# A change to a kernel

A Trainium2 kernel in raw Bass. Each change is traced through the code before it is run; then its result is given, and at the end why.

## The inputs

The reference program's inputs, by name, type and shape:

~~~text
dense_ctx: float32 [512, 16]
ids: int32 [512, 39]
tbl_0: float32 [125000, 16]
tbl_1: float32 [125000, 16]
tbl_2: float32 [1250, 16]
tbl_3: float32 [1250, 16]
tbl_4: float32 [12500, 16]
tbl_5: float32 [1000, 16]
tbl_6: float32 [1250, 16]
tbl_7: float32 [125000, 16]
tbl_8: float32 [1000, 16]
tbl_9: float32 [1000, 16]
tbl_10: float32 [1000, 16]
tbl_11: float32 [1250, 16]
tbl_12: float32 [1250, 16]
tbl_13: float32 [1250, 16]
tbl_14: float32 [1250, 16]
tbl_15: float32 [1250, 16]
tbl_16: float32 [12500, 16]
tbl_17: float32 [1000, 16]
tbl_18: float32 [12500, 16]
tbl_19: float32 [1000, 16]
tbl_20: float32 [1250, 16]
tbl_21: float32 [125000, 16]
tbl_22: float32 [125000, 16]
tbl_23: float32 [125000, 16]
tbl_24: float32 [1250, 16]
tbl_25: float32 [125000, 16]
tbl_26: float32 [125000, 16]
tbl_27: float32 [1000, 16]
tbl_28: float32 [125000, 16]
tbl_29: float32 [12500, 16]
tbl_30: float32 [12500, 16]
tbl_31: float32 [1000, 16]
tbl_32: float32 [1250, 16]
tbl_33: float32 [12500, 16]
tbl_34: float32 [12500, 16]
tbl_35: float32 [125000, 16]
tbl_36: float32 [1250, 16]
tbl_37: float32 [125000, 16]
tbl_38: float32 [1250, 16]
W_top1: float32 [400, 512]
b_top1: float32 [512]
W_top2: float32 [512, 256]
b_top2: float32 [256]
W_top3: float32 [256, 1]
L0_rec_W0: float32 [128, 1521]
L0_rec_b0: float32 [128]
L0_rec_W1: float32 [128, 4992]
L0_rec_b1: float32 [128]
L0_rec_W2: float32 [128, 4992]
L0_rec_b2: float32 [128]
~~~

## The kernel

This version passes the check below. Parts that the changes do not touch are left out, as marked.

~~~python
from contextlib import ExitStack
import concourse.bass as bass
from concourse import mybir
F32 = mybir.dt.float32
F32R = mybir.dt.float32r
I32 = mybir.dt.int32
ALU = mybir.AluOpType
ACT = mybir.ActivationFunctionType
AX = mybir.AxisListType
P = 128
BATCH, FIELDS, DIM, HID = 512, 39, 16, 128
CTX = 16
TOP1, TOP2 = 512, 256
TILE_B = P // DIM
TILES = 4
GROUP_B = TILE_B * TILES
GROUP_N = P * TILES
GROUPS = BATCH // GROUP_B
NT = GROUPS * TILES
QUARTERS = P // GROUP_B
PER_Q = -(-FIELDS // QUARTERS)
SHORT_Q = FIELDS - PER_Q * (QUARTERS - 1)
COLS = QUARTERS * PER_Q
REPS, CHUNKS = 3, 7
ROWS = REPS * FIELDS
LAST_ROWS = 2 * FIELDS
HALF = (FIELDS - 1) // 2
BANK_F = 4
BANKS = -(-FIELDS // BANK_F)
LAST_F = FIELDS - BANK_F * (BANKS - 1)
GRAM = FIELDS + 1
ACT_BANKS = (1, 2, 4, 5, 7, 8, 9)
DVE_BANKS = (0, 3, 6)
N_ACT, N_DVE = len(ACT_BANKS), len(DVE_BANKS)
ACT_RING, DVE_RING = 4, 2
RING = ACT_RING + DVE_RING
N_ACC = 2
BEGINS = DVE_BANKS[0:N_ACC]
PARTS = N_ACC * BANK_F + 1
DVE_ORDER = (("sum before", 8), ("scale", 0), ("sum before", 9), ("scale", 3), ("sum", 1), ("sum", 2),
             ("sum", 4), ("fold before", 0), ("scale", 6), ("sum", 5), ("sum", 7), ("sum", 6))
SEAM_ORDER = tuple(x for x in DVE_ORDER if x[0] != "fold before") + (("fold before", 0),)
SUM_ORDER = (1, 2, 4, 5, 7, 6, 8, 9)
N_SUM = len(SUM_ORDER)
GRAM_AT = 3
GRAM_COPY_AT = 4
GATHERS_OF_TILE = (2, 4, 4, 0)
LAYER0_SLOTS = ((0, GRAM_AT), (0, 9), (1, 4), (1, 8), (2, 4), (2, 9), (3, 4))
HIGH_SLOT = (3, 4)
FIRST_LAYER0_SLOTS = ((1, 8), (2, 0), (2, 2), (2, 5), (2, 8), (3, 1), (3, 4))
SECOND_LAYER0_SLOTS = ((0, 9), (1, 4), (1, 8), (2, 2), (2, 6), (2, 9), (3, 4))
FIRST_DIMS_SLOT = (1, 4)
NEXT_DIMS = 3
AGAIN_Q = 2
ROWS_D = FIELDS + AGAIN_Q * PER_Q
STORES = QUARTERS + AGAIN_Q
# ... lines 57 to 59 left out
LOW_AT = 4
Z0_TILE = 1
DIMS_SLOT = (0, 2)
Z0_HIGH_SLOT = (2, 7)
WARM = 24
DIMS_TURN = 7
EARLY = 4
THREE = (4, 5)
TWICE = (4,)
STACKED = CHUNKS - 1
SPLIT = THREE + (STACKED,)
ACT_HIGH = {5: (1, 7), 6: (1, 9)}
FIRST_SPLIT = 2
PLAIN = 8
SPLIT_RING = 4
CTX_AT = (0, 32, 64)
CTX_ROWS = CTX_AT[2] + CTX
H1_AT, H2_AT = 0, TOP1 // P
CTX_TURN_SLOT, CTX_COPY_SLOT = (1, 1), (1, 2)
def fields_of(m):
    return BANK_F if m < BANKS - 1 else LAST_F
def tower(nc, dense_ctx, ids, table, bases, W_top1, b_top1, W_top2, b_top2, W_top3,
          W0, b0, W1, b1, W2, b2, out):
    ctx = ExitStack()
    with ctx:
        def sb(name, shape, dt=F32):
            return ctx.enter_context(nc.sbuf_tensor(name, shape, dt))
        def pb(name):
            return ctx.enter_context(nc.psum_tensor(name, [P, 512], F32))
        def sem(name):
            return ctx.enter_context(nc.semaphore(name))
# ... lines 91 to 105 left out
        w0t = sb("w0t", [ROWS, CHUNKS, HID])
        w1h = sb("w1h", [P, FIELDS * HID], F32R)
        w1l = sb("w1l", [P, FIELDS * HID], F32R)
        w2t = sb("w2t", [P, FIELDS, HID])
        b1c = sb("b1c", [P, HID])
        acc = [sb(f"acc{u}", [P, HID, PARTS]) for u in range(2)]
        x2 = [sb(f"x2_{u}", [P, HID]) for u in range(2)]
        bdiag = [sb(f"bdiag{u}", [P, TILE_B, GRAM]) for u in range(2)]
        spare = [sb(f"spare{i}", [P, BATCH], F32R) for i in range(8)]
        ctx_wide = sb("ctx_wide", [P, TOP1], F32R)
        ctx_tall = sb("ctx_tall", [P, BATCH], F32R)
        gram = sb("gram", [P, GRAM, BATCH])
        z0 = sb("z0", [P, BATCH])
        x1s = sb("x1s", [P, GROUP_B, DIM])
        b0c = sb("b0c", [P, 1])
        b2c = sb("b2c", [P, 1])
        b2s = sb("b2s", [P, 1])
        wt3 = sb("wt3", [P, TOP2 // P])
        bt1 = sb("bt1", [P, TOP1 // P])
        bt2 = sb("bt2", [P, TOP2 // P])
        dctx = sb("dctx", [P, BATCH // P, CTX_ROWS])
        yrow = x0r[0:1, :]
        flat = gram[:, :, :].rearrange("p c b -> p (c b)")
        w1raw = flat[:, 0:FIELDS * HID]
        w0raw = flat[:, 10240:10240 + FIELDS * FIELDS]
        w0sym = flat[:, 12288:12288 + CHUNKS * ROWS]
        pairs = late[0:ROWS, :].rearrange("p (c n) -> p c n", c=CHUNKS)
        wt1 = late[:, 0:3 * TOP1].rearrange("p (c n) -> p c n", c=3)
        wt2 = late[:, 3 * TOP1:3 * TOP1 + TOP1 // P * TOP2].rearrange("p (c n) -> p c n", n=TOP2)
        wt1c = late[0:CTX_ROWS, 5 * GROUP_N:6 * GROUP_N]
        wt1h, wt1l = spare[0:3], spare[3:6]
        z1_at, z2_at = (slice(k * BATCH, (k + 1) * BATCH) for k in range(SPLIT_RING - 2, SPLIT_RING))
        zh = [spare[6][:, :], w1h[:, z1_at], w1h[:, z2_at]]
        zl = [spare[7][:, :], w1l[:, z1_at], w1l[:, z2_at]]
        h1 = [gram[:, H1_AT + c, :] for c in range(TOP1 // P)]
        h2 = [gram[:, H2_AT + c, :] for c in range(TOP2 // P)]
        ctx_w = ctx_wide[0:CTX_ROWS, :]
        ctx_x = ctx_tall[0:CTX_ROWS, :]
        w0h = ctx_wide[:, :].rearrange("p (i h) -> p i h", h=HID)
        w0l = ctx_tall[:, :].rearrange("p (i h) -> p i h", h=HID)
        pair_h = [spare[2 * i] for i in range(len(SPLIT))]
        pair_l = [spare[2 * i + 1] for i in range(len(SPLIT))]
        low_tmp = pair_l[-1]
        shifted = [flat[:, 13312 + i * TILES * ROWS:13312 + (i + 1) * TILES * ROWS].rearrange("p (t r) -> p t r", t=TILES)
                   for i in range(4)]
        w2h, w2l = w1h, w1l
        gram_h = [b[:, :] for b in x1h] + [w1h[:, i * BATCH:(i + 1) * BATCH] for i in range(SPLIT_RING - 2)]
        gram_l = [b[:, :] for b in x1l] + [w1l[:, i * BATCH:(i + 1) * BATCH] for i in range(SPLIT_RING - 2)]
        x0d = nc.dram_tensor("x0_scratch", [2, ROWS_D, GROUP_N], F32, kind="Internal").ap()
        yb = [pb(f"yb{i}") for i in range(RING)]
        ya, yd = yb[0:ACT_RING], yb[ACT_RING:RING]
        p0 = pb("p0")
        pq = pb("pq")
        ids_in = sem("ids_in")
        ids_rest = sem("ids_rest")
        idx_ready = sem("idx_ready")
        gathered = [sem(f"gathered{u}") for u in range(2)]
        embq_ready = sem("embq_ready")
        embt_in = sem("embt_in")
        w0_in = sem("w0_in")
        w1_in = sem("w1_in")
        w2_in = [sem(f"w2_in{h}") for h in range(len(W2_PIECES) - 1)]
        w2_turned = sem("w2_turned")
        w2_back = sem("w2_back")
        shifted_ready = sem("shifted_ready")
        shifted_turned = sem("shifted_turned")
        small_in = sem("small_in")
        b1_in = sem("b1_in")
        dense_in = sem("dense_in")
        consts = sem("consts")
        w0_sym = sem("w0_sym")
# ... lines 177 to 193 left out
        w0_stacked = sem("w0_stacked")
        pair_high = sem("pair_high")
        pair_high_by_pool = sem("pair_high_by_pool")
        pair_low = sem("pair_low")
        pair_stacked = sem("pair_stacked")
        x1h_ready = sem("x1h_ready")
        x1l_ready = sem("x1l_ready")
        z0_ready = sem("z0_ready")
        bank_ready = sem("bank_ready")
        act_scaled = sem("act_scaled")
        dve_scaled = sem("dve_scaled")
        summed = sem("summed")
        x2_ready = sem("x2_ready")
        bdiag_ready = sem("bdiag_ready")
        gram_done = sem("gram_done")
        gram_copied = sem("gram_copied")
        w2_high = sem("w2_high")
        w2_low = sem("w2_low")
        gram_high = sem("gram_high")
        gram_low = sem("gram_low")
        gram_used = sem("gram_used")
        z2_done = sem("z2_done")
        late_clear = sem("late_clear")
        dense_split = sem("dense_split")
        ctx_in = sem("ctx_in")
        ctx_turned = sem("ctx_turned")
        ctx_high = sem("ctx_high")
        ctx_low = sem("ctx_low")
        z0_part = sem("z0_part")
        z_high = sem("z_high")
        z_low = sem("z_low")
        z1_low = sem("z1_low")
        z2_low = sem("z2_low")
        bias_ready = sem("bias_ready")
        h1_done = sem("h1_done")
        h1_ready = sem("h1_ready")
        h2_done = sem("h2_done")
        h2_ready = sem("h2_ready")
        y_done = sem("y_done")
        y_ready = sem("y_ready")
        y_out = sem("y_out")
        def y_bank(t, m):
            if m in ACT_BANKS:
                return ya[(t * N_ACT + ACT_BANKS.index(m)) % ACT_RING]
            return yd[(t * N_DVE + DVE_BANKS.index(m)) % DVE_RING]
        def sums_by(T, m):
            return T * N_SUM + SUM_ORDER.index(m) + 1
        ACT_SPLIT = tuple(c for c in SPLIT if c in ACT_HIGH)
        POOL_SPLIT = tuple(c for c in SPLIT if c not in ACT_HIGH)
        def highs(g, c):
            by = ACT_SPLIT if c in ACT_SPLIT else POOL_SPLIT
            return (g - FIRST_SPLIT) * len(by) + by.index(c) + 1
        def lows(g, c):
            return (g - FIRST_SPLIT) * len(SPLIT) + SPLIT.index(c) + 1
        def at_least(T, n):
            return not isinstance(T, int) or T >= n
        W_BANKS = -(-FIELDS // 4)
        W0_BANKS = -(-CHUNKS // 4)
        TURNS = W0_BANKS + W_BANKS + W2_FIRST
        def w2_columns(b0, b1):
            return slice(4 * b0 * HID, min(4 * b1, FIELDS) * HID)
        def w2_piece(b):
            return sum(b >= cut for cut in W2_PIECES[1:])
        def w2_before(T, m):
            return sum(slot < (T, m) for slot in W2_SLOTS)
        def split_weights(b):
            j = PLAIN + 4 * b
            return j * HID, min(j + 4, FIELDS) * HID
        W2_SPLITS = -(-(FIELDS - PLAIN) // 4)
        w2flat = w2t[:, :, :].rearrange("p j h -> p (j h)")
        def samples(eng, g, u, quarters):
            for h in quarters:
                eng.dma_start(embt[u * GROUP_B:(u + 1) * GROUP_B, :, h * PER_Q:(h + 1) * PER_Q],
                              embq[u][h * GROUP_B:(h + 1) * GROUP_B, :, :]).then_inc(embt_in, 16)
        def columns(eng, dst, u, done, tiles):
            for t in tiles:
                b = u * GROUP_B + t * TILE_B
                eng.dma_start(dst[:, t, :], embt[b:b + TILE_B, :, :]).then_inc(done, 16)
        block = ctx.enter_context(nc.Block())
        @block.sync
        def _(sp):
# ... lines 275 to 279 left out
            sp.dma_start(w2flat[:, w], W2[:, w]).then_inc(w2_in[0], 16)
            with nc.allow_non_contiguous_dma(reason="a few bias columns"):
                sp.dma_start(wt3[:, :], W_top3.rearrange("(c p) n -> p (c n)", p=P)).then_inc(small_in, 16)
                sp.dma_start(bt1[:, :], b_top1.rearrange("(c p) -> p c", p=P)).then_inc(small_in, 16)
                sp.dma_start(bt2[:, :], b_top2.rearrange("(c p) -> p c", p=P)).then_inc(small_in, 16)
            def store_rows(g, u):
                if at_least(g, 3):
                    sp.wait_ge(pairs_ready, (g - 1) * CHUNKS)
                    sp.sem_inc(sp_waited, 1)
                for k in range(STORES):
                    q = k % QUARTERS
                    n = PER_Q if q < QUARTERS - 1 else SHORT_Q
                    row = q * PER_Q + k // QUARTERS * FIELDS
                    first = x0d[u, row:row + n, :]
                    dst = bass.AP(first.tensor, first.offset, [[DIM, GROUP_B], [GROUP_N, n], [1, DIM]])
                    sp.dma_start(dst, emb[u][q * GROUP_B:(q + 1) * GROUP_B, 0:n, :]).then_inc(x0d_out, 16)
            def load_rows(g, u):
                sp.wait_ge(x0d_out, g * (16 * STORES))
                sp.sem_inc(sp_waited, 1)
                sp.wait_ge(pairs_ready, g * CHUNKS)
                first = x0d[u, 0:FIELDS, :]
                sp.dma_start(x0r[0:ROWS, :], bass.AP(first.tensor, first.offset, [[0, REPS], [GROUP_N, FIELDS], [1, GROUP_N]])
                             ).then_inc(x0r_in, 16)
            def stack_pairs(g):
                i = SPLIT.index(STACKED)
                sp.wait_ge(pair_low, lows(g, STACKED))
                sp.dma_start(pair_h[i][LAST_ROWS:ROWS, :].bitcast(F32), pair_h[i][0:FIELDS, :].bitcast(F32)).then_inc(pair_stacked, 16)
                sp.dma_start(pair_l[i][LAST_ROWS:ROWS, :].bitcast(F32), pair_h[i][FIELDS:LAST_ROWS, :].bitcast(F32)).then_inc(pair_stacked, 16)
            def stack_weights():
                i = SPLIT.index(STACKED)
                sp.wait_ge(w0_low, len(SPLIT))
                sp.dma_start(w0h[LAST_ROWS:ROWS, i, :].bitcast(F32), low_tmp[0:FIELDS, 0:HID].bitcast(F32)).then_inc(w0_stacked, 16)
                sp.dma_start(w0l[LAST_ROWS:ROWS, i, :].bitcast(F32), low_tmp[FIELDS:LAST_ROWS, 0:HID].bitcast(F32)).then_inc(w0_stacked, 16)
            def load_rolled(g, u):
                for h, (c0, c1) in enumerate(((0, EARLY), (EARLY, CHUNKS))):
                    if h == 1 and at_least(g, FIRST_SPLIT + 1):
                        stack_pairs(g - 1)
                    sp.wait_ge(l0_done if h == 1 else l0_early, g)
                    for q in range(REPS):
                        n = c1 - c0 - (1 if q == REPS - 1 and c1 == CHUNKS else 0)
                        first = x0d[u, c0 + CHUNKS * q:c0 + CHUNKS * q + FIELDS, :]
                        row = first.ap[0][0]
                        src = bass.AP(first.tensor, first.offset, [[row, FIELDS], [row, n], [1, GROUP_N]])
                        sp.dma_start(pairs[q * FIELDS:(q + 1) * FIELDS, c0:c0 + n, :], src).then_inc(rolled_in[h], 16)
            def load_w2(h):
                w = w2_columns(W2_PIECES[h], W2_PIECES[h + 1])
                sp.dma_start(w2flat[:, w], W2[:, w]).then_inc(w2_in[h], 16)
            def prepare(g, u):
                sp.wait_ge(embq_ready, g + 1)
                samples(sp, g, u, range(QUARTERS))
                store_rows(g, u)
                load_rows(g, u)
                load_rolled(g, u)
# ... lines 333 to 368 left out
            sp.wait_ge(l0_done, GROUPS)
            sp.dma_start(wt1, W_top1[0:3 * P, :].rearrange("(c p) n -> p c n", p=P)).then_inc(dense_in, 16)
            sp.wait_ge(late_clear, 1)
            for at in CTX_AT:
                sp.dma_start(wt1c[at:at + CTX, :], W_top1[3 * P:3 * P + CTX, :]).then_inc(dense_in, 16)
            sp.dma_start(wt2, W_top2.rearrange("(c p) n -> p c n", p=P)).then_inc(dense_in, 16)
            sp.wait_ge(y_ready, 1)
            sp.dma_start(out.rearrange("b n -> n b"), yrow).then_inc(y_out, 16)
            sp.wait_ge(y_out, 16)
        @block.gpsimd
        def _(pool):
            def rows_of(g, u):
                pool.tensor_tensor(idx[u][:, 0:SHORT_Q], ids_all[:, g, 0:SHORT_Q] if isinstance(g, int) else
                                   ids_all[:, bass.ds(g, 1), 0:SHORT_Q].rearrange("p g i -> p (g i)"),
                                   base[:, 0:SHORT_Q], ALU.add).then_inc(idx_ready, 1)
                n = (QUARTERS - 1) * GROUP_B
                pool.tensor_tensor(idx[u][0:n, SHORT_Q:PER_Q], ids_all[0:n, g, SHORT_Q:PER_Q] if isinstance(g, int) else
                                   ids_all[0:n, bass.ds(g, 1), SHORT_Q:PER_Q].rearrange("p g i -> p (g i)"),
                                   base[0:n, SHORT_Q:PER_Q], ALU.add).then_inc(idx_ready, 1)
            def gather(u, i):
                n = P if i < SHORT_Q else (QUARTERS - 1) * GROUP_B
                pool.indirect_dma_start(emb[u][0:n, i, :], None, table[:, :],
                                        bass.IndirectOffsetOnAxis(idx[u][0:n, i:i + 1], 0)).then_inc(gathered[u], 16)
# ... lines 392 to 426 left out
            def spread(g, t, u):
                T = g * TILES + t
                if t == 0:
                    pool.wait_ge(x0t_in[u], (g + 2 - u) * (8 * TILES))
                if at_least(T, 2):
                    pool.wait_ge(gram_done, T - 1)
                pool.tensor_tensor(bdiag[t % 2][:, :, 0:FIELDS],
                                   mask[:, :, None].to_broadcast([P, TILE_B, FIELDS]),
                                   x0t[u][:, t, None, 0:FIELDS].to_broadcast([P, TILE_B, FIELDS]),
                                   ALU.mult).then_inc(bdiag_ready, 1)
            def sum_dims(g, u):
                steps = DIM.bit_length() - 1
                pool.wait_ge(x1l_ready, g + 1)
                pool.tensor_tensor(x1s[:, :, :], x1h[u][:, :].bitcast(F32).rearrange("p (b d) -> p b d", d=DIM),
                                   x1l[u][:, :].bitcast(F32).rearrange("p (b d) -> p b d", d=DIM), ALU.add).then_inc(z0_part, 1)
                for k in range(1, steps):
                    n = DIM >> k
                    pool.wait_ge(z0_part, g * steps + k)
                    pool.tensor_tensor(x1s[:, :, 0:n], x1s[:, :, 0:n], x1s[:, :, n:2 * n], ALU.add).then_inc(z0_part, 1)
                pool.wait_ge(z0_part, (g + 1) * steps)
                pool.tensor_tensor(z0[:, bass.ds(g * GROUP_B, GROUP_B)], x1s[:, :, 0], x1s[:, :, 1], ALU.add).then_inc(z0_ready, 1)
            def pair_chunk(g, c):
                rows = ROWS if c < CHUNKS - 1 else LAST_ROWS
                if c == 0:
                    pool.wait_ge(x0r_in, g * 16)
                if c in (0, EARLY):
                    pool.wait_ge(rolled_in[c // EARLY], g * (16 * REPS))
                if c in TWICE and at_least(g, FIRST_SPLIT):
                    pool.tensor_tensor(pair_h[SPLIT.index(c)][0:rows, :], pairs[0:rows, c, :], x0r[0:rows, :],
                                       ALU.mult).then_inc(pair_high_by_pool, 1)
                    pool.wait_ge(pair_high_by_pool, highs(g, c))
                pool.tensor_tensor(pairs[0:rows, c, :], pairs[0:rows, c, :], x0r[0:rows, :],
                                   ALU.mult).then_inc(pairs_ready, 1)
            def low_weights():
                for i, c in enumerate(SPLIT):
                    rows = ROWS if c < CHUNKS - 1 else LAST_ROWS
                    dst = w0l[0:rows, i, :] if c != STACKED else low_tmp[0:rows, 0:HID]
                    pool.wait_ge(w0_high, i + 1)
                    pool.tensor_tensor(dst, w0t[0:rows, c, :], w0h[0:rows, i, :].bitcast(F32), ALU.subtract).then_inc(w0_low, 1)
            def low_pairs(g, c):
                if not at_least(g, FIRST_SPLIT):
                    return
                rows = ROWS if c < CHUNKS - 1 else LAST_ROWS
                h, l = pair_h[SPLIT.index(c)], pair_l[SPLIT.index(c)]
                if c in TWICE:
                    pool.wait_ge(pairs_ready, g * CHUNKS + c + 1)
                else:
                    pool.wait_ge(pair_high, highs(g, c))
                pool.tensor_tensor(l[0:rows, :], pairs[0:rows, c, :], h[0:rows, :].bitcast(F32),
                                   ALU.subtract).then_inc(pair_low, 1)
            def period(g, u, after):
                todo = list(range(PER_Q)) if after > 2 else []
# ... lines 479 to 514 left out
            def split_dense(t):
                if t == 0:
                    pool.wait_ge(dense_in, 16 * 5)
                    for c in range(3):
                        pool.tensor_copy(wt1h[c][:, :], wt1[:, c, :]).then_inc(dense_split, 1)
                if t == 1:
                    pool.wait_ge(dense_split, 3)
                    for c in range(3):
                        pool.tensor_tensor(wt1l[c][:, :], wt1[:, c, :], wt1h[c][:, :].bitcast(F32),
                                           ALU.subtract).then_inc(dense_split, 1)
                if t == 2:
                    low = slice(CTX_AT[2], CTX_AT[2] + CTX)
                    pool.wait_ge(late_clear, 1)
                    pool.tensor_copy(ctx_w[:, :], wt1c).then_inc(dense_split, 1)
                    pool.wait_ge(dense_split, 7)
                    pool.tensor_tensor(ctx_w[low, :], wt1c[low, :], ctx_w[low, :].bitcast(F32), ALU.subtract).then_inc(dense_split, 1)
                    pool.wait_ge(dense_split, 8)
            for t in range(TILES):
# ... lines 533 to 536 left out
            pool.wait_ge(z_high, 1)
            pool.tensor_tensor(zl[0], z0[:, :], zh[0].bitcast(F32), ALU.subtract).then_inc(z_low, 1)
        @block.scalar
        def _(act):
            act.dma_start(base[:, :], bases).then_inc(ids_in, 16)
            act.wait_ge(ids_in, 16 * 2)
            with nc.allow_non_contiguous_dma(reason="a few bias columns"):
                act.dma_start(b0c[:, :], b0.rearrange("(p n) -> p n", n=1)).then_inc(small_in, 16)
                act.dma_start(b2c[:, :], b2.rearrange("(p n) -> p n", n=1)).then_inc(small_in, 16)
            act.dma_start(b1c[:, :], b1.rearrange("(a h) -> a h", a=1).to_broadcast([P, HID])).then_inc(b1_in, 16)
            def copy_weights(n):
                act.wait_ge(w_turned, n + 1)
                if n < W0_BANKS:
                    for i in range(4 * n, min(4 * n + 4, CHUNKS)):
                        rows = ROWS if i < CHUNKS - 1 else LAST_ROWS
                        op = act.activation(w0t[0:rows, i, :], yb[n % RING][0:rows, (i % 4) * HID:(i % 4 + 1) * HID], ACT.Copy)
                    op.then_inc(w_hi, 1)
                else:
                    j = 4 * (n - W0_BANKS)
                    w = min(4, FIELDS - j) * HID
                    act.activation(w1h[:, j * HID:j * HID + w], yb[n % RING][:, 0:w], ACT.Copy).then_inc(w_hi, 1)
            def copy_fields():
                act.wait_ge(x0_turned, 1)
                act.activation(x0r[:, :], pq[0:ROWS, :], ACT.Copy).then_inc(x0r_ready, 1)
            def dims_outside(g, half_g, u):
                act.wait_ge(gathered[u], (half_g + 1) * (16 * PER_Q))
                if at_least(g, 2):
                    act.wait_ge(embt_in, (g - 1) * (16 * QUARTERS))
                act.activation(embq[u][:, :, :], emb[u][:, :, :].rearrange("p i d -> p d i"),
                               ACT.Copy).then_inc(embq_ready, 1)
            def three_times():
                act.wait_ge(x0a_in, 16 * TILES)
                act.activation(x0t3[:, :, :].rearrange("p t (r j) -> p t r j", r=REPS),
                               x0a[:, :, None, 0:FIELDS].to_broadcast([P, TILES, REPS, FIELDS]),
                               ACT.Copy).then_inc(x0t3_ready, 1)
            def shift_fields(c):
                reps = REPS if c < CHUNKS - 1 else REPS - 1
                first = x0t3[:, :, c:c + FIELDS]
                rows, tiles, cols = first.ap
                if c == 0:
                    act.wait_ge(x0t3_ready, 1)
                if c >= len(shifted):
                    act.wait_ge(shifted_turned, c - len(shifted) + 1)
                act.activation(shifted[c % len(shifted)][:, :, 0:reps * FIELDS].rearrange("p t (r j) -> p t r j", r=reps),
                               bass.AP(first.tensor, first.offset, [rows, tiles, [CHUNKS, reps], cols]),
                               ACT.Copy).then_inc(shifted_ready, 1)
            def copy_w2(b):
                w = w2_columns(b, b + 1)
                act.wait_ge(w2_turned, b - W2_FIRST + 1)
                act.activation(w2flat[:, w], pq[:, 0:w.stop - w.start], ACT.Copy).then_inc(w2_back, 1)
            def high_part(g, u):
                act.wait_ge(l0_done, g + 1)
                if at_least(g, 2):
                    act.wait_ge(bank_ready, (g - 1) * (TILES * BANKS))
                act.activation(x1h[u][:, :], p0[:, :], ACT.Identity, bias=b0c[:, :]).then_inc(x1h_ready, 1)
            def copy_gram(T):
                act.wait_ge(gram_done, T + 1)
                act.activation(gram[:, :, bass.ds(T * TILE_B, TILE_B)],
                               pq[:, 0:TILE_B * GRAM].rearrange("p (b c) -> p c b", c=GRAM),
                               ACT.Copy).then_inc(gram_copied, 1)
            def high_weights():
                for i, c in enumerate(SPLIT):
                    rows = ROWS if c < CHUNKS - 1 else LAST_ROWS
                    op = act.activation(w0h[0:rows, i, :], w0t[0:rows, c, :], ACT.Copy)
                    if c == STACKED:
                        op = act.activation(w0l[0:rows, i, :], w0t[0:rows, c, :], ACT.Copy)
                    op.then_inc(w0_high, 1)
            def high_pairs(g, c):
                rows = ROWS if c < CHUNKS - 1 else LAST_ROWS
                act.wait_ge(pairs_ready, g * CHUNKS + c + 1)
                act.activation(pair_h[SPLIT.index(c)][0:rows, :], pairs[0:rows, c, :], ACT.Copy).then_inc(pair_high, 1)
            def scale(g, t, u, m):
                T = g * TILES + t
                if t == 0 and m == ACT_BANKS[0]:
                    act.wait_ge(x0t_in[u], (g + 2 - u) * (8 * TILES))
                act.wait_ge(bank_ready, T * BANKS + m + 1)
                y = y_bank(t, m)
                for i in range(fields_of(m)):
                    j = BANK_F * m + i
                    part = y[:, i * HID:(i + 1) * HID]
                    op = act.activation(part, part, ACT.Copy, scale=x0t[u][:, t, j:j + 1])
                op.then_inc(act_scaled, 1)
            def period(g, half_g, u, more):
                for t in range(TILES):
                    T = g * TILES + t
                    for m in range(BANKS):
# ... lines 623 to 635 left out
                        if more == 0 and (t, m) == CTX_COPY_SLOT:
                            act.wait_ge(ctx_turned, 1)
                            act.activation(ctx_x[:, :], p0[0:CTX_ROWS, :], ACT.Copy).then_inc(ctx_high, 1)
                        if more == 0 and (t, m) == Z0_HIGH_SLOT:
                            act.wait_ge(z0_ready, GROUPS)
                            act.activation(zh[0], z0[:, :], ACT.Copy).then_inc(z_high, 1)
                        if m == GRAM_COPY_AT and at_least(T, 2):
                            copy_gram(T - 2)
# ... lines 644 to 660 left out
            act.wait_ge(small_in, 16 * 5)
            act.activation(b2s[:, :], b2c[:, :], ACT.Copy, scale=float(DIM)).then_inc(bias_ready, 1)
            act.wait_ge(b1_in, 16)
            for u in range(2):
                act.activation(acc[u][:, :, PARTS - 1], b1c[:, :], ACT.Copy).then_inc(bias_ready, 1)
            high_weights()
            high_part(0, 0)
            period(0, 0, 0, 2)
            period(1, 0, 1, 2)
            for it in range(1, GROUPS // 2 - 1):
                period(it * 2, it, 0, 2)
                period(it * 2 + 1, it, 1, 2)
            period(GROUPS - 2, GROUPS // 2 - 1, 0, 1)
            period(GROUPS - 1, GROUPS // 2 - 1, 1, 0)
            def w2_high_part(b):
                lo, hi = split_weights(b)
                if b == 0:
                    act.wait_ge(bank_ready, NT * BANKS)
                act.activation(w2h[:, lo:hi], w2flat[:, lo:hi], ACT.Copy).then_inc(w2_high, 1)
            def gram_high_part(i):
                r = i % SPLIT_RING
                if i == 0:
                    act.wait_ge(gram_copied, NT)
                if i >= SPLIT_RING:
                    act.wait_ge(gram_used, i - SPLIT_RING + 1)
                act.activation(gram_h[r], gram[:, PLAIN + i, :], ACT.Copy).then_inc(gram_high, 1)
            copy_gram(NT - 2)
            for b in range(W2_SPLITS // 2):
                w2_high_part(b)
            copy_gram(NT - 1)
            for i in range(FIELDS - PLAIN):
                gram_high_part(i)
                if 1 <= i <= W2_SPLITS - W2_SPLITS // 2:
                    w2_high_part(W2_SPLITS // 2 + i - 1)
                if i == 2 * SPLIT_RING:
                    act.activation(zh[1], gram[:, FIELDS, :], ACT.Copy).then_inc(z_high, 1)
            act.wait_ge(z2_done, 1)
            act.activation(zh[2], p0[:, :], ACT.Identity, bias=b2s[:, :]).then_inc(z_high, 1)
            for c in range(TOP1 // P):
                act.wait_ge(h1_done, c + 1)
                act.activation(h1[c], yb[c][:, :], ACT.Relu, bias=bt1[:, c:c + 1]).then_inc(h1_ready, 1)
            for c in range(TOP2 // P):
                act.wait_ge(h2_done, c + 1)
                act.activation(h2[c], yd[c][:, :], ACT.Relu, bias=bt2[:, c:c + 1]).then_inc(h2_ready, 1)
            act.wait_ge(y_done, 1)
            act.activation(yrow, p0[0:1, :], ACT.Copy).then_inc(y_ready, 1)
        @block.vector
        def _(dve):
            dve.wait_ge(w0_in, 16)
            step = FIELDS + 1
            def cut(at, n):
                return w0raw[:, at:at + step * (n - 1) + 1:step]
            for s in range(HALF + 1):
                at = (s % CHUNKS) * ROWS + (s // CHUNKS) * FIELDS
                n = FIELDS - s
                if s == 0:
                    dve.tensor_copy(w0sym[:, at:at + FIELDS], cut(0, FIELDS)).then_inc(w0_sym, 1)
                else:
                    dve.tensor_tensor(w0sym[:, at:at + n], cut(s, n), cut(FIELDS * s, n), ALU.add).then_inc(w0_sym, 1)
                    dve.tensor_tensor(w0sym[:, at + n:at + FIELDS], cut(step * n + s - FIELDS, s),
                                      cut(step * n + FIELDS * (s - FIELDS), s), ALU.add).then_inc(w0_sym, 1)
            def low_weights(n):
                j = 4 * ((n - W0_BANKS) % W_BANKS)
                w = min(4, FIELDS - j) * HID
                dve.wait_ge(w_turned, n + 1)
                if n >= W0_BANKS + W_BANKS:
                    dve.tensor_copy(w2flat[:, j * HID:j * HID + w], yb[n % RING][:, 0:w]).then_inc(w_lo, 1)
                    return
                dve.wait_ge(w_hi, n + 1)
                dve.tensor_tensor(w1l[:, j * HID:j * HID + w], yb[n % RING][:, 0:w],
                                  w1h[:, j * HID:j * HID + w].bitcast(F32), ALU.subtract).then_inc(w_lo, 1)
            def low_part(g, u):
                dve.wait_ge(x1h_ready, g + 1)
                dve.scalar_tensor_tensor(out=x1l[u][:, :], in0=p0[:, :], scalar=b0c[:, :],
                                         in1=x1h[u][:, :].bitcast(F32), op0=ALU.add,
                                         op1=ALU.subtract).then_inc(x1l_ready, 1)
            def parts(y, n):
                return y[:, 0:n * HID].rearrange("p (j h) -> p h j", h=HID)
            def scale(g, t, u, m):
                T = g * TILES + t
# ... lines 741 to 755 left out
            def add_bank(T, t, m):
# ... lines 757 to 767 left out
                part = acc[t % 2][:, :, at:at + n]
                dve.tensor_tensor(part, part, parts(y_bank(t, m), n), ALU.add).then_inc(summed, 1)
            def fold(T, t):
                dve.wait_ge(summed, (T + 1) * N_SUM)
                if at_least(T, 2):
                    dve.wait_ge(gram_done, T - 1)
                dve.tensor_reduce(x2[t % 2][:, :], acc[t % 2][:, :, :], AX.X, ALU.add).then_inc(x2_ready, 1)
            def period(g, u, more):
                for t in range(TILES):
                    T = g * TILES + t
                    for kind, m in SEAM_ORDER if t == TILES - 1 and more else DVE_ORDER:
# ... lines 779 to 789 left out
                        if not more and t == 1 and (kind, m) == ("sum", LOW_AT):
                            low = slice(CTX_AT[1], CTX_AT[1] + CTX)
                            dve.wait_ge(ctx_high, 1)
                            dve.tensor_tensor(ctx_x[low, :], p0[low, :], ctx_x[low, :].bitcast(F32),
                                              ALU.subtract).then_inc(ctx_low, 1)
            for n in range(W0_BANKS, TURNS):
                low_weights(n)
            dve.wait_ge(x0r_ready, 1)
            for c in range(CHUNKS):
                rows = ROWS if c < CHUNKS - 1 else LAST_ROWS
                dve.wait_ge(shifted_turned, c + 1)
                dve.tensor_tensor(pairs[0:rows, c, :], yb[(TURNS + c) % RING][0:rows, :], x0r[0:rows, :],
                                  ALU.mult).then_inc(pairs_ready, 1)
            low_part(0, 0)
            dve.wait_ge(bias_ready, 3)
            period(0, 0, True)
            period(1, 1, True)
            with dve.Fori(1, GROUPS // 2 - 1) as it:
                period(it * 2, 0, True)
                period(it * 2 + 1, 1, True)
            period(GROUPS - 2, 0, True)
            period(GROUPS - 1, 1, False)
            for kind, m in DVE_ORDER:
                if kind == "sum before":
                    add_bank(NT - 1, TILES - 1, m)
            fold(NT - 1, TILES - 1)
            def w2_low_part(b):
                lo, hi = split_weights(b)
                dve.wait_ge(w2_high, b + 1)
                dve.tensor_tensor(w2l[:, lo:hi], w2flat[:, lo:hi], w2h[:, lo:hi].bitcast(F32),
                                  ALU.subtract).then_inc(w2_low, 1)
            for b in range(W2_SPLITS // 2):
                w2_low_part(b)
            for i in range(FIELDS - PLAIN):
                r = i % SPLIT_RING
                if i >= SPLIT_RING:
                    dve.wait_ge(gram_used, i - SPLIT_RING + 1)
                dve.wait_ge(gram_high, i + 1)
                dve.tensor_tensor(gram_l[r], gram[:, PLAIN + i, :], gram_h[r].bitcast(F32),
                                  ALU.subtract).then_inc(gram_low, 1)
                if 1 <= i <= W2_SPLITS - W2_SPLITS // 2:
                    w2_low_part(W2_SPLITS // 2 + i - 1)
                if i == 3 * SPLIT_RING:
                    dve.wait_ge(z_high, 2)
                    dve.tensor_tensor(zl[1], gram[:, FIELDS, :], zh[1].bitcast(F32), ALU.subtract).then_inc(z1_low, 1)
            dve.wait_ge(z_high, 3)
            dve.scalar_tensor_tensor(out=zl[2], in0=p0[:, :], scalar=b2s[:, :], in1=zh[2].bitcast(F32),
                                     op0=ALU.add, op1=ALU.subtract).then_inc(z2_low, 1)
        @block.tensor
        def _(pe):
            pe.wait_ge(consts, 9)
            pe.wait_ge(w0_sym, 2 * HALF + 1)
            def wait_bank(n):
                if n < W0_BANKS + RING:
                    if n >= RING:
                        pe.wait_ge(w_hi, n - RING + 1)
                else:
                    pe.wait_ge(w_lo, n - RING - W0_BANKS + 1)
            def turn_weights(n):
                if n >= RING:
                    wait_bank(n)
                if n == W0_BANKS:
                    pe.wait_ge(w1_in, 16)
                if n == W0_BANKS + W_BANKS:
                    pe.wait_ge(w2_in[0], 16)
                if n < W0_BANKS:
                    for i in range(4 * n, min(4 * n + 4, CHUNKS)):
                        rows = ROWS if i < CHUNKS - 1 else LAST_ROWS
                        op = pe.transpose(yb[n % RING][0:rows, (i % 4) * HID:(i % 4 + 1) * HID],
                                          w0sym[:, i * ROWS:i * ROWS + rows], ident[:, :])
                else:
                    raw = w1raw if n < W0_BANKS + W_BANKS else w2flat
                    j0 = 4 * ((n - W0_BANKS) % W_BANKS)
                    for j in range(j0, min(j0 + 4, FIELDS)):
                        op = pe.transpose(yb[n % RING][:, (j - j0) * HID:(j - j0 + 1) * HID],
                                          raw[:, j * HID:(j + 1) * HID], ident[:, :])
                op.then_inc(w_turned, 1)
            def turn_fields():
                pe.wait_ge(x0t3_ready, 1)
                for t in range(TILES):
                    op = pe.transpose(pq[0:ROWS, t * P:(t + 1) * P], x0t3[:, t, :], ident[:, :])
                op.then_inc(x0_turned, 1)
            def turn_shifted(c):
                rows = ROWS if c < CHUNKS - 1 else LAST_ROWS
                y = yb[(TURNS + c) % RING]
                pe.wait_ge(shifted_ready, c + 1)
                if c < RING:
                    pe.wait_ge(w_lo, TURNS + c - RING - W0_BANKS + 1)
                else:
                    pe.wait_ge(pairs_ready, c - RING + 1)
                for t in range(TILES):
                    op = pe.transpose(y[0:rows, t * P:(t + 1) * P], shifted[c % len(shifted)][:, t, 0:rows], ident[:, :])
                op.then_inc(shifted_turned, 1)
            def turn_w2(T, m, b):
                pe.wait_ge(w2_in[w2_piece(b)], 16)
                if b > W2_FIRST:
                    pe.wait_ge(w2_back, b - W2_FIRST)
                for j in range(4 * b, min(4 * b + 4, FIELDS)):
                    op = pe.transpose(pq[:, (j % 4) * HID:(j % 4 + 1) * HID], w2t[:, j, :], ident[:, :])
                op.then_inc(w2_turned, 1)
            def layer0(g, c):
# ... lines 891 to 894 left out
                if c in SPLIT and at_least(g, FIRST_SPLIT):
# ... lines 896 to 903 left out
                    if c == STACKED:
                        pe.wait_ge(pair_stacked, (g - FIRST_SPLIT + 1) * (16 * 2))
                        pe.matmul(p0[:, :], wh, h, start=False, stop=False)
                        op = pe.matmul(p0[:, :], wl, l, start=False, stop=True)
                    else:
                        if c in ACT_SPLIT:
                            pe.wait_ge(pair_high, highs(g, c))
                        else:
                            pe.wait_ge(pair_high_by_pool, highs(g, c))
                        pe.matmul(p0[:, :], wh, h, start=False, stop=False)
                        pe.matmul(p0[:, :], wl, h, start=False, stop=False)
                        pe.wait_ge(pair_low, lows(g, c))
                        op = pe.matmul(p0[:, :], wh, l, start=False, stop=False)
                else:
                    pe.wait_ge(pairs_ready, g * CHUNKS + c + 1)
# ... lines 919 to 924 left out
            def gram_product(T, p):
                pe.wait_ge(x2_ready, T + 1)
                pe.wait_ge(bdiag_ready, T + 1)
                if at_least(T, 1):
                    pe.wait_ge(gram_copied, T)
                pe.matmul(pq[:, 0:TILE_B * GRAM], x2[p][:, :], bdiag[p][:, :, :].rearrange("p b c -> p (b c)"),
                          start=True, stop=True).then_inc(gram_done, 1)
            def bank_free(T, m):
                if m in BEGINS:
                    pe.wait_ge(dve_scaled, T * N_DVE + BEGINS.index(m) + 1)
                else:
                    pe.wait_ge(summed, sums_by(T, m))
            def layer1_bank(g, t, u, m, low=None):
                T = g * TILES + t
# ... lines 939 to 946 left out
                at = BANK_F * m * HID
                cols = slice(t * P, (t + 1) * P)
                hi, lo = x1h[u][:, cols], x1l[u][:, cols]
                pe.matmul(y[:, 0:w], hi, w1h[:, at:at + w], start=True, stop=False)
                pe.matmul(y[:, 0:w], hi, w1l[:, at:at + w], start=False, stop=False)
                if low is not None:
                    pe.wait_ge(x1l_ready, low)
                pe.matmul(y[:, 0:w], lo, w1h[:, at:at + w], start=False,
                          stop=True).then_inc(bank_ready, 1)
            def period(g, u, more):
                pe.wait_ge(x1h_ready, g + 1)
                for t in range(TILES):
                    T = g * TILES + t
                    for m in range(BANKS):
# ... lines 961 to 971 left out
                        if (t, m) == CTX_TURN_SLOT and more == 0:
                            pe.wait_ge(ctx_in, 16 * 3)
                            pe.wait_ge(x1l_ready, GROUPS)
                            for c in range(BATCH // P):
                                op = pe.transpose(p0[0:CTX_ROWS, c * P:(c + 1) * P], dctx[:, c, :], ident[:, :])
                            op.then_inc(ctx_turned, 1)
# ... lines 978 to 1001 left out
            def layer2_plain(h):
                cols = slice(h * BATCH // 2, (h + 1) * BATCH // 2)
                for j in range(PLAIN):
                    pe.matmul(p0[:, cols], w2t[:, j, :], gram[:, j, cols], start=(h == 0 and j == 0), stop=False)
            pe.wait_ge(ctx_low, 1)
            pe.wait_ge(gram_copied, NT // 2)
            layer2_plain(0)
            def first_terms(c):
                cols = slice(c * P, (c + 1) * P)
                pe.matmul(yb[c][:, :], wt1h[0][:, cols], zh[0], start=True, stop=False)
                pe.matmul(yb[c][:, :], wt1l[0][:, cols], zh[0], start=False, stop=False)
                pe.matmul(yb[c][:, :], wt1h[0][:, cols], zl[0], start=False, stop=False)
                pe.matmul(yb[c][:, :], ctx_w[:, cols], ctx_x[:, :], start=False, stop=False)
            pe.wait_ge(z_high, 1)
            pe.wait_ge(z_low, 1)
            pe.wait_ge(dense_split, 8)
            pe.wait_ge(summed, NT * N_SUM)
            first_terms(0)
            gram_product(NT - 1, 1)
            for c in range(1, TOP1 // P):
                first_terms(c)
            pe.wait_ge(gram_copied, NT)
            layer2_plain(1)
            for i in range(FIELDS - PLAIN):
                r, j = i % SPLIT_RING, PLAIN + i
                w = slice(j * HID, (j + 1) * HID)
                pe.wait_ge(w2_high, i // 4 + 1)
                pe.wait_ge(gram_high, i + 1)
                pe.matmul(p0[:, :], w2h[:, w], gram_h[r], start=False, stop=False)
                pe.wait_ge(w2_low, i // 4 + 1)
                pe.matmul(p0[:, :], w2l[:, w], gram_h[r], start=False, stop=False)
                pe.wait_ge(gram_low, i + 1)
                op = pe.matmul(p0[:, :], w2h[:, w], gram_l[r], start=False, stop=(j == FIELDS - 1))
                op.then_inc(z2_done if j == FIELDS - 1 else gram_used, 1)
            pe.wait_ge(z_high, 2)
            pe.wait_ge(z1_low, 1)
            for c in range(TOP1 // P):
                cols = slice(c * P, (c + 1) * P)
                pe.matmul(yb[c][:, :], wt1h[1][:, cols], zh[1], start=False, stop=False)
                pe.matmul(yb[c][:, :], wt1l[1][:, cols], zh[1], start=False, stop=False)
                pe.matmul(yb[c][:, :], wt1h[1][:, cols], zl[1], start=False, stop=False)
            pe.wait_ge(z_high, 3)
            for c in range(TOP1 // P):
                cols = slice(c * P, (c + 1) * P)
                pe.matmul(yb[c][:, :], wt1h[2][:, cols], zh[2], start=False, stop=False)
                pe.matmul(yb[c][:, :], wt1l[2][:, cols], zh[2], start=False, stop=False)
            pe.wait_ge(z2_low, 1)
            pe.wait_ge(dense_in, 16 * 5)
            for c in range(TOP1 // P):
                pe.matmul(yb[c][:, :], wt1h[2][:, c * P:(c + 1) * P], zl[2], start=False,
                          stop=True).then_inc(h1_done, 1)
            for c in range(TOP1 // P):
                pe.wait_ge(h1_ready, c + 1)
                for o in range(TOP2 // P):
                    op = pe.matmul(yd[o][:, :], wt2[:, c, o * P:(o + 1) * P], h1[c],
                                   start=(c == 0), stop=(c == TOP1 // P - 1))
                    if c == TOP1 // P - 1:
                        op.then_inc(h2_done, 1)
            for c in range(TOP2 // P):
                pe.wait_ge(h2_ready, c + 1)
                op = pe.matmul(p0[0:1, :], wt3[:, c:c + 1], h2[c], start=(c == 0), stop=(c == TOP2 // P - 1))
            op.then_inc(y_done, 1)
_REST = ["W_top1", "b_top1", "W_top2", "b_top2", "W_top3", "L0_rec_W0", "L0_rec_b0",
         "L0_rec_W1", "L0_rec_b1", "L0_rec_W2", "L0_rec_b2"]
def kernel(**inputs):
    import numpy as _np
    import concourse.bacc as _bacc
    from concourse import mybir as _mybir
    from concourse.bass_utils import run_bass_kernel_spmd as _run
    nc = _bacc.Bacc("TRN2", target_bir_lowering=False, num_devices=1,
                     dynamic_dma_scratch_size=8192)
    arrays, aps = {}, {}
    tables = [_np.asarray(inputs[f"tbl_{j}"]) for j in range(FIELDS)]
    begins = [0]
    for t in tables[:-1]:
        begins.append(begins[-1] + t.shape[0])
    begins += [0] * (COLS - FIELDS)
    laid = {"table": _np.concatenate(tables, axis=0),
            "bases": _np.repeat(_np.array(begins, _np.int32).reshape(QUARTERS, PER_Q), GROUP_B, axis=0)}
    given = _np.asarray(inputs["ids"])
    ids = _np.zeros((BATCH, COLS), given.dtype)
    ids[:, :FIELDS] = given
    laid["ids"] = ids.reshape(GROUPS, GROUP_B, QUARTERS, PER_Q).transpose(2, 1, 0, 3).reshape(P, GROUPS, PER_Q)
    for name in ["dense_ctx", "ids", "table", "bases"] + _REST:
        a = _np.ascontiguousarray(laid[name] if name in laid else inputs[name])
        arrays[f"in_{name}_dram"] = a
        aps[name] = nc.dram_tensor(f"in_{name}_dram", a.shape, _mybir.dt.from_np(a.dtype),
                                   kind="ExternalInput").ap()
    out = nc.dram_tensor("out_0_dram", (BATCH, 1), _mybir.dt.float32, kind="ExternalOutput").ap()
    tower(nc, aps["dense_ctx"], aps["ids"], aps["table"], aps["bases"], *[aps[n] for n in _REST], out)
    r = _run(nc, [arrays], core_ids=[0])
    return r.results[0]["out_0_dram"]
~~~

## The check

Each version is built for the chip and then run in the instruction-level simulator with its race detector on. The run must end, and the outputs must be finite and agree with the reference within bounds. A version can fail by a data race, a semaphore race, a deadlock, NaN or inf, wrong values, a read of memory that it has not written, or a refusal by the build. The simulator fills memory that was never written with NaN and refuses most reads of bytes that still belong to an earlier tile.

## Change 1, to the kernel above

~~~diff
--- before.py
+++ after.py
@@ -138,6 +138,9 @@
         zh = [spare[6][:, :], w1h[:, z1_at], w1h[:, z2_at]]
         zl = [spare[7][:, :], w1l[:, z1_at], w1l[:, z2_at]]
         h1 = [gram[:, H1_AT + c, :] for c in range(TOP1 // P)]
+        h1h, h1l = ([w[:, (SPLIT_RING + c) * BATCH:(SPLIT_RING + c + 1) * BATCH] for c in range(TOP1 // P)]
+                    for w in (w1h, w1l))
+        wt2h, wt2l = (w[:, 0:TOP1 // P * TOP2].rearrange("p (c n) -> p c n", n=TOP2) for w in (w1h, w1l))
         h2 = [gram[:, H2_AT + c, :] for c in range(TOP2 // P)]
         ctx_w = ctx_wide[0:CTX_ROWS, :]
         ctx_x = ctx_tall[0:CTX_ROWS, :]
@@ -226,7 +229,12 @@
         z2_low = sem("z2_low")
         bias_ready = sem("bias_ready")
         h1_done = sem("h1_done")
-        h1_ready = sem("h1_ready")
+        h1_high = sem("h1_high")
+        h1_whole = sem("h1_whole")
+        h1_last = sem("h1_last")
+        h1_low = sem("h1_low")
+        wt2_high = sem("wt2_high")
+        wt2_low = sem("wt2_low")
         h2_done = sem("h2_done")
         h2_ready = sem("h2_ready")
         y_done = sem("y_done")
@@ -696,9 +704,15 @@
                     act.activation(zh[1], gram[:, FIELDS, :], ACT.Copy).then_inc(z_high, 1)
             act.wait_ge(z2_done, 1)
             act.activation(zh[2], p0[:, :], ACT.Identity, bias=b2s[:, :]).then_inc(z_high, 1)
+            act.wait_ge(dense_in, 16 * 5)
+            for i in range(2):
+                half = slice(2 * i, 2 * i + 2)
+                act.activation(wt2h[:, half, :], wt2[:, half, :], ACT.Copy).then_inc(wt2_high, 1)
             for c in range(TOP1 // P):
                 act.wait_ge(h1_done, c + 1)
-                act.activation(h1[c], yb[c][:, :], ACT.Relu, bias=bt1[:, c:c + 1]).then_inc(h1_ready, 1)
+                act.activation(h1h[c], yb[c][:, :], ACT.Relu, bias=bt1[:, c:c + 1]).then_inc(h1_high, 1)
+            c = TOP1 // P - 1
+            act.activation(h1[c], yb[c][:, :], ACT.Relu, bias=bt1[:, c:c + 1]).then_inc(h1_last, 1)
             for c in range(TOP2 // P):
                 act.wait_ge(h2_done, c + 1)
                 act.activation(h2[c], yd[c][:, :], ACT.Relu, bias=bt2[:, c:c + 1]).then_inc(h2_ready, 1)
@@ -835,6 +849,19 @@
             dve.wait_ge(z_high, 3)
             dve.scalar_tensor_tensor(out=zl[2], in0=p0[:, :], scalar=b2s[:, :], in1=zh[2].bitcast(F32),
                                      op0=ALU.add, op1=ALU.subtract).then_inc(z2_low, 1)
+            for i in range(2):
+                half = slice(2 * i, 2 * i + 2)
+                dve.wait_ge(wt2_high, i + 1)
+                dve.tensor_tensor(wt2l[:, half, :], wt2[:, half, :], wt2h[:, half, :].bitcast(F32),
+                                  ALU.subtract).then_inc(wt2_low, 1)
+            for c in range(TOP1 // P):
+                dve.wait_ge(h1_high, c + 1)
+                if c < TOP1 // P - 1:
+                    dve.tensor_scalar(h1[c], yb[c][:, :], bt1[:, c:c + 1], 0.0, ALU.add, ALU.max).then_inc(h1_whole, 1)
+                    dve.wait_ge(h1_whole, c + 1)
+                else:
+                    dve.wait_ge(h1_last, 1)
+                dve.tensor_tensor(h1l[c], h1[c], h1h[c].bitcast(F32), ALU.subtract).then_inc(h1_low, 1)
         @block.tensor
         def _(pe):
             pe.wait_ge(consts, 9)
@@ -1050,13 +1077,20 @@
             for c in range(TOP1 // P):
                 pe.matmul(yb[c][:, :], wt1h[2][:, c * P:(c + 1) * P], zl[2], start=False,
                           stop=True).then_inc(h1_done, 1)
+            pe.wait_ge(wt2_high, 2)
+            pe.wait_ge(wt2_low, 2)
             for c in range(TOP1 // P):
-                pe.wait_ge(h1_ready, c + 1)
+                pe.wait_ge(h1_high, c + 1)
                 for o in range(TOP2 // P):
-                    op = pe.matmul(yd[o][:, :], wt2[:, c, o * P:(o + 1) * P], h1[c],
-                                   start=(c == 0), stop=(c == TOP1 // P - 1))
-                    if c == TOP1 // P - 1:
-                        op.then_inc(h2_done, 1)
+                    cols = slice(o * P, (o + 1) * P)
+                    pe.matmul(yd[o][:, :], wt2h[:, c, cols], h1h[c], start=(c == 0), stop=False)
+                    pe.matmul(yd[o][:, :], wt2l[:, c, cols], h1h[c], start=False, stop=False)
+            for o in range(TOP2 // P):
+                for c in range(TOP1 // P):
+                    pe.wait_ge(h1_low, c + 1)
+                    op = pe.matmul(yd[o][:, :], wt2h[:, c, o * P:(o + 1) * P], h1l[c],
+                                   start=False, stop=(c == TOP1 // P - 1))
+                op.then_inc(h2_done, 1)
             for c in range(TOP2 // P):
                 pe.wait_ge(h2_ready, c + 1)
                 op = pe.matmul(p0[0:1, :], wt3[:, c:c + 1], h2[c], start=(c == 0), stop=(c == TOP2 // P - 1))
~~~

### Trace

1. The diff, hunk by hunk.
- Hunk 1: new views. `h1h[c]`, `h1l[c]` are columns (4+c)*512 to (5+c)*512 of `w1h`, `w1l` (F32R), together 2048..4096. `wt2h`, `wt2l` are columns 0..1024 of the same tensors, shape [128, 4, 256].
- Hunk 2: `h1_ready` goes; `h1_high`, `h1_whole`, `h1_last`, `h1_low`, `wt2_high`, `wt2_low` arrive.
- Hunk 3 (ScalarE): two copies `wt2` to `wt2h`; the Relu of `yb[c]` now writes `h1h[c]`; one more Relu of `yb[3]` writes `h1[3]`.
- Hunk 4 (VectorE): `wt2l`; `h1[c]` for c = 0..2 read out of PSUM `yb[c]`; `h1l[c]`.
- Hunk 5 (TensorE): the second top layer into `yd[o]` becomes three F32R products per chunk.

2. Bounds and overlap. `w1h` has 39*128 = 4992 columns, so 4096 fits. With `SPLIT_RING = 4`, `z1_at` is k=2 (1024..1536) and `z2_at` is k=3 (1536..2048). `wt2h` ends at 1024 and `h1h` starts at 2048, so `zh[1]`, `zh[2]`, `zl[1]`, `zl[2]` stay untouched. No SBUF is added. Semaphores grow by five net; the Trainium skill, "Trainium Kernel Development and Optimization", gives 256 per core; the visible names and the 17 hidden lines amount to about 80.

3. Earlier tenants of columns 0..1024: `gram_h[2]`, `gram_h[3]` and `gram_l[2]`, `gram_l[3]`. Can `wt2h` overwrite them while still read? TensorE reads them in the loop i = 0..30; the last trip increments `z2_done` on its final matmul. The Trainium skill, "TensorE: Matmul & The Clock Gate", states that matmuls complete in program order, so `z2_done` covers all trips. ScalarE has `act.wait_ge(z2_done, 1)` ahead of the copies. VectorE reads `gram_h[r]` in the instruction that increments `gram_low`; TensorE does `pe.wait_ge(gram_low, i + 1)` up to 31 before the final matmul. ScalarE's own writes of `gram_h` are covered by `pe.wait_ge(gram_high, i + 1)`. For `wt2l`: `dve.wait_ge(wt2_high, i + 1)` follows an increment issued after the `z2_done` wait. Ordered on both sides.

4. Source `wt2`. `dense_in` gets 16 from `wt1`, 3*16 from `wt1c`, 16 from `wt2`: 80 in all. `act.wait_ge(dense_in, 16 * 5)` is the full count, which only all five DMAs can meet. VectorE's read of `wt2` sits behind `wt2_high`, incremented after that wait. Halves 0:2 and 2:4 cover c = 0..3 in both `wt2h` and `wt2l`, and TensorE waits for 2 on each.

5. Earlier tenants of columns 2048..4096: `w2h`, `w2l` (from `PLAIN * HID` = 1024 to 4992). Readers are the layer-2 matmuls and `w2_low_part`, which TensorE waited for with `pe.wait_ge(w2_low, i // 4 + 1)`, reaching 8 at i = 28..30, equal to `W2_SPLITS` = 8. `h1h[c]` is written after `act.wait_ge(h1_done, c + 1)`, `h1l[c]` after `dve.wait_ge(h1_high, c + 1)`. Both lie behind the layer-2 matmuls, so nothing of W2 is lost.

6. The Trainium skill, "PSUM — Partial Sum Buffer", warns that two engines on one bank and quadrant collide, read against read included. Does ScalarE meet VectorE in a bank?
- c=0: TensorE's last write to `yb[0]` increments `h1_done` to 1. ScalarE reads, `h1_high` = 1. VectorE reads after `dve.wait_ge(h1_high, 1)`. ScalarE has moved to `yb[1]`, another bank.
- c=1, c=2: likewise with values 2 and 3; ScalarE never returns to those banks.
- c=3: ScalarE reads `yb[3]` twice; VectorE takes the `else` branch and does not read PSUM.
The second read of `yb[3]` follows `act.wait_ge(h1_done, 4)` on the same queue. TensorE afterwards writes only `yd[0]`, `yd[1]` (`yb[4]`, `yb[5]`) and `p0`. No bank has two engines at once.

7. `h1[c]` = `gram[:, c, :]`, c = 0..3, now written by VectorE for c < 3. Earlier readers are `layer2_plain` matmuls of `gram[:, j, cols]`, j < 8, all before `h1_done`; earlier writer `copy_gram` is behind `pe.wait_ge(gram_copied, NT)`. The chain `h1_done`, `h1_high` orders the new write. The same-engine read in `dve.tensor_tensor(h1l[c], h1[c], ...)` is guarded by `dve.wait_ge(h1_whole, c + 1)`, values 1, 2, 3, and for c=3 by `dve.wait_ge(h1_last, 1)`. `h1h[c]` is read after `h1_high` reaches c+1. `h2` uses `gram[:, 4]` and `gram[:, 5]`, disjoint from `h1`.

8. `bt1` is a new VectorE operand, loaded on `small_in`. Is the load seen? Five printed DMAs increment it; ScalarE does `act.wait_ge(small_in, 16 * 5)` and then increments `bias_ready`; `dve.wait_ge(bias_ready, 3)` passes the order on long before.

9. Legality. `tensor_scalar` has one PSUM tensor input, one fp32 pointer scalar in SBUF and an immediate, all from partition 0. The subtractions have two SBUF inputs starting at partition 0, fp32 in and F32R out. The new matmuls pair F32R with F32R: stationary [128,128], moving [128,512], output 512 fp32, exactly one bank. Is the old ScalarE write of `zh[2]` a neighbour hazard for the `wt2h` copy? They touch 1536..2048 and 0..1024, with different sources. A Relu with an F32R output is new; the Trainium skill does not say whether that pairing is restricted, so a small build risk remains.

10. Accumulation. `start=(c == 0)` on the first matmul into each `yd[o]`, separate banks; the matmul after it has `start=False`. `stop` falls on c=3 of the last loop. The terms are wh*hh + wl*hh + wh*hl, omitting only low times low. Both engines compute max(x + b, 0) in fp32, so `h1l` is the rounding remainder. Prior users of `yd` finished before `pe.wait_ge(summed, NT * N_SUM)` as far as printed; `add_bank` and `scale` are partly left out.

11. Counts and cycles. `h2_done` increments once per o, 1 then 2; ScalarE reads `yd[0]` while TensorE writes `yd[1]`. Each new semaphore has one incrementing engine. The removed `h1_ready` wait is replaced by `h1_high` and `h1_low`. Order: ScalarE `z_high`=3, copies; VectorE `z2_low` comes before its `wt2_high` wait, so TensorE reaches `h1_done` without `wt2l`; ScalarE issues `h1_last` before waiting on `h2_done`; VectorE then brings `h1_low` to 4. No cycle forms. The later write of `p0[0:1, :]` stays behind `z2_low`.

12. Weighing. No fault was found. The riskiest new accesses are VectorE's read of `yb[c]`, closed by `dve.wait_ge(h1_high, c + 1)`, and the overwrite of `gram_h[2..3]` by `wt2h`, closed by `act.wait_ge(z2_done, 1)`. A build refusal is the remaining small risk. The version should pass.

Verdict before the run: it passes the check (chance of passing: 88 in 100).

### Result

The version passed the check.

## Why change 1 passed

A near version failed with a data race:

~~~text
PsumBankConflict: PSUM bank conflict (core 0): Activation READ(yb0) and the earlier DVE READ(yb0) both use PSUM bank 0, partitions 0-31, and nothing orders them: the earlier instruction is DVE instruction #890 and engine Activation is only synchronized with DVE instructions through #887.
[cut]
~~~

From that version to this one:

~~~diff
--- before.py
+++ after.py
@@ -856,11 +856,10 @@
                                   ALU.subtract).then_inc(wt2_low, 1)
             for c in range(TOP1 // P):
+                dve.wait_ge(h1_high, c + 1)
                 if c < TOP1 // P - 1:
-                    dve.wait_ge(h1_done, c + 1)
                     dve.tensor_scalar(h1[c], yb[c][:, :], bt1[:, c:c + 1], 0.0, ALU.add, ALU.max).then_inc(h1_whole, 1)
                     dve.wait_ge(h1_whole, c + 1)
                 else:
                     dve.wait_ge(h1_last, 1)
-                dve.wait_ge(h1_high, c + 1)
                 dve.tensor_tensor(h1l[c], h1[c], h1h[c].bitcast(F32), ALU.subtract).then_inc(h1_low, 1)
         @block.tensor
~~~

The change could most easily have broken at the PSUM banks `yb[0]`, `yb[1]` and `yb[2]`, which gain a second reader: ScalarE's `act.activation(h1h[c], yb[c][:, :], ACT.Relu, ...)` and VectorE's `dve.tensor_scalar(h1[c], yb[c][:, :], ...)`. The deciding rule comes from the Trainium skill, "PSUM — Partial Sum Buffer": two engines on one bank and quadrant collide, read against read included. The message applies the same rule.

The line that keeps it right is `dve.wait_ge(h1_high, c + 1)` at the head of VectorE's loop. `h1_high` is incremented on ScalarE's read of `yb[c]`, so VectorE enters the bank only after that read has completed. ScalarE's second read goes to `yb[3]` alone, which VectorE's `else` branch never reads.

In the near version VectorE had `dve.wait_ge(h1_done, c + 1)` before the `tensor_scalar`, and the `h1_high` wait only after it. Both engines were released by the same matmul and nothing ordered them against each other. The message names "Activation READ(yb0)" and "the earlier DVE READ(yb0)" in bank 0, which matches c = 0; #890 is likely that `tensor_scalar`. By the skill page such a collision gives an error status and wrong reads on a chip; neither version was run on one.

The trace in hindsight. Step 6 decided it: it named the two readers of `yb[c]` and closed on `dve.wait_ge(h1_high, c + 1)`, the wait that stands too late in the near version. The pass settles step 9's doubt: the build accepts a Relu with an F32R output; the chip is not run. Step 2's "about 80" semaphores is an estimate over left-out lines. Step 8 counted five printed `small_in` DMAs and assumed no more in left-out lines. Step 10 rested on the partly left-out `add_bank` and `scale` for earlier users of `yd`, and said so.

To carry over. When a change gives a PSUM bank a second reading engine, check that the two reads are ordered, for example by one reader waiting on a semaphore incremented by the other reader's instruction. A shared wait on the producing matmul orders neither reader against the other.
